# A change to a kernel

A Trainium2 kernel in Tile for eight cores. Each change is traced through the code before it is run; then its result is given, and at the end why.

## The inputs

From the reference program:

~~~python
kernel_name = 'mk_prb_d1_jaxref_r4_67fb46'
~~~

The reference program's inputs, by name, type and shape, before any split over the cores:

~~~text
L0_attn_x: bfloat16 [16, 512, 256]
L0_attn_Wq: bfloat16 [256, 256]
L0_attn_bq: bfloat16 [256]
L0_attn_Wk: bfloat16 [256, 256]
L0_attn_bk: bfloat16 [256]
L0_attn_Wv: bfloat16 [256, 256]
L0_attn_bv: bfloat16 [256]
L0_attn_Wo: bfloat16 [256, 256]
L0_attn_bo: bfloat16 [256]
L0_ffn_gate_weight: bfloat16 [16, 256]
L0_ffn_expert_up: bfloat16 [16, 256, 128]
L0_ffn_expert_down: bfloat16 [16, 128, 256]
L0_ffn_shared_up: bfloat16 [256, 512]
L0_ffn_shared_down: bfloat16 [512, 256]
~~~

## The kernel

This version passes the check below.

~~~python
import contextlib
import numpy as np
import concourse.bass as bass
from concourse import mybir
from concourse.libnrt import (
    PhysicalAddress,
    get_dma_mask_from_physical,
    logical_to_physical_core_id,
)
BF = mybir.dt.bfloat16
F32 = mybir.dt.float32
I32 = mybir.dt.int32
U16 = mybir.dt.uint16
ALU = mybir.AluOpType
ACT = mybir.ActivationFunctionType
AX = mybir.AxisListType
ENG = mybir.EngineType
N_CORES = 8
P = 128
H = 256
NT = 8
NB = 2
TPB = 4
E = 16
I = 128
PIECES = [(0, 2), (2, 4), (4, 6), (6, 7), (7, 8)]
def input_shard_spec():
    return {"L0_attn_x": (("core_a", "core_b", "hbm"), None, None)}
def _const_bf():
    r = np.zeros((P, 32), dtype=np.float32)
    for c in range(P):
        r[c, (127 - c) // 4] = 16.0 ** ((127 - c) % 4)
    return np.concatenate([np.eye(P, dtype=np.float32), r], axis=1)
def _const_f():
    tagb = (4 * (np.arange(P) // 32) * 0x1111).astype(np.float32)[:, None]
    idx = np.arange(4, dtype=np.float32)
    row = np.concatenate([3.0 - idx, idx]).astype(np.float32)
    bits = np.concatenate([3 - np.arange(4), 7 - np.arange(8)]).astype(np.int32).view(np.float32)
    row = np.concatenate([row, bits])
    return np.concatenate([tagb, np.tile(row[None, :], (P, 1))], axis=1).astype(np.float32)
def kernel(tc, ins, outs):
    nc = tc.nc
    out = outs[0]
    x = ins["L0_attn_x"]
    wq, wk, wv, wo = (ins["L0_attn_W" + c] for c in "qkvo")
    bq, bk, bv, bo = (ins["L0_attn_b" + c] for c in "qkvo")
    gate = ins["L0_ffn_gate_weight"]
    eup, edn = ins["L0_ffn_expert_up"], ins["L0_ffn_expert_down"]
    sup, sdn = ins["L0_ffn_shared_up"], ins["L0_ffn_shared_down"]
    cb_arr = _const_bf()
    cf_arr = _const_f()
    cb_d = nc.inline_tensor(cb_arr.astype(mybir.dt.np(BF)))
    cf_d = nc.inline_tensor(cf_arr)
    with contextlib.ExitStack() as es:
        wp = es.enter_context(tc.tile_pool(name="w", bufs=1))
        ap = es.enter_context(tc.tile_pool(name="a", bufs=1))
        rp = es.enter_context(tc.tile_pool(name="r", bufs=2))
        mp = es.enter_context(tc.tile_pool(name="mm", bufs=4, space=bass.MemoryType.PSUM))
        hp = es.enter_context(tc.tile_pool(name="ht", bufs=2, space=bass.MemoryType.PSUM))
        cp = es.enter_context(tc.tile_pool(name="acc", bufs=2, space=bass.MemoryType.PSUM))
        gath = ap.tile([P, N_CORES, NT, H], BF, name="gath")
        mine = ap.tile([P, NT, H], BF, name="mine")
        cc = es.enter_context(
            tc.collective(
                replica_groups=[list(range(N_CORES))], shared_outs=[gath[:]], sems=len(PIECES)
            )
        )
        es.enter_context(
            tc.manual_schedule(engines={ENG.PE, ENG.Activation, ENG.DVE, ENG.Pool, ENG.SP})
        )
        def mm(shape=(P, 512), dt=F32):
            return mp.tile(list(shape), dt, name="mm", tag="mm")
        def ht(shape=(P, 512), dt=F32):
            return hp.tile(list(shape), dt, name="ht", tag="ht")
        def acc(shape=(P, 512), dt=F32):
            return cp.tile(list(shape), dt, name="acc", tag="acc")
        xin = ap.tile([P, NT, H], BF, name="xin")
        cb = wp.tile([P, P + 32], BF, name="cb")
        cf = wp.tile([P, 21], F32, name="cf")
        wqn = wp.tile([P, 2, H], BF, name="wqn")
        wkn = wp.tile([P, 2, H], BF, name="wkn")
        won = wp.tile([P, 2, H], BF, name="won")
        wvn = wp.tile([P, 2, H], BF, name="wvn")
        gn = wp.tile([E + 1, H], BF, name="gn")
        brow = wp.tile([2, 2, H], BF, name="brow")
        bob = wp.tile([P, H], BF, name="bob")
        sun = wp.tile([P, 2, 512], BF, name="sun")
        sdw = wp.tile([P, 4, H], BF, name="sdw")
        wu = [wp.tile([P, 4, 512], BF, name=f"wu{k}") for k in range(2)]
        wd = wp.tile([P, 4, 4, H], BF, name="wd")
        def load_x(pr):
            b, n = divmod(2 * pr, TPB)
            nc.sync.dma_start(
                out=xin[:, 2 * pr : 2 * pr + 2, :],
                in_=x[b].rearrange("(p n) c -> p n c", n=TPB)[:, n : n + 2, :],
            )
        def load_w(e, dst, src):
            e.dma_start(out=dst[:], in_=src.rearrange("(k p) c -> p k c", p=P))
        nc.gpsimd.memset(brow[:], 1.0)
        load_x(0)
        nc.scalar.dma_start(out=cb[:], in_=cb_d[:, :])
        load_w(nc.scalar, wkn, wk)
        load_x(1)
        nc.sync.dma_start(out=gn[0:E, :], in_=gate[:, :])
        nc.sync.dma_start(out=gn[E : E + 1, :], in_=bv[None, :])
        load_w(nc.scalar, wqn, wq)
        load_x(2)
        load_x(3)
        nc.sync.dma_start(out=brow[0:1, 0, :], in_=bk[None, :])
        nc.sync.dma_start(out=brow[0:1, 1, :], in_=bq[None, :])
        nc.scalar.dma_start(out=cf[:], in_=cf_d[:, :])
        load_w(nc.sync, won, wo)
        load_w(nc.sync, wvn, wv)
        nc.sync.dma_start(out=bob[:], in_=bo[None, :].to_broadcast([P, H]))
        load_w(nc.sync, sun, sup)
        for k in range(2):
            nc.sync.dma_start(
                out=wu[k][:].rearrange("p b (m i) -> p (b m) i", m=4),
                in_=eup[:, k * P : (k + 1) * P, :].rearrange("e p i -> p e i"),
            )
        load_w(nc.sync, sdw, sdn)
        nc.sync.dma_start(
            out=wd[:].rearrange("p b m c -> p (b m) c"),
            in_=edn.rearrange("e p c -> p e c"),
        )
        ident = cb[:, 0:P]
        rmat = cb[:, P : P + 32]
        tagb = cf[:, 0:1]
        lohi = cf[:, 1:9]
        gidx = cf[:, 5:9]
        gbits = cf[:, 9:13].bitcast(I32)
        sbits = cf[:, 13:21].bitcast(I32)
        ones = wp.tile([P, P], BF, name="ones")
        nc.vector.memset(ones[:], 1.0)
        warm = wp.tile([P, 512], BF, name="warm")
        nc.vector.memset(warm[:], 1.0)
        neg1 = wp.tile([P, 1], F32, name="neg1")
        nc.vector.memset(neg1[:], -1.0)
        mhalf = wp.tile([P, 2], F32, name="mhalf")
        nc.gpsimd.memset(mhalf[:], -0.5)
        dmy = wp.tile([P, 1], F32, name="dmy")
        nc.scalar.activation(dmy[:], neg1[:], ACT.Exp)
        def warmup(n):
            wps = ht()
            for _ in range(n):
                nc.tensor.matmul(wps[:], ones[:], warm[:], start=True, stop=True)
        warmup(6)
        def transpose_w(src, name):
            ps = acc((P, 2, H), BF)
            for k in range(2):
                for o in range(2):
                    nc.tensor.transpose(
                        ps[:, k, o * P : (o + 1) * P], src[:, o, k * P : (k + 1) * P], ident
                    )
            dst = wp.tile([P, 2, H], BF, name=name)
            nc.scalar.copy(dst[:], ps[:])
            return dst
        st = ap.tile([P, NT, 6], F32, name="st")
        mv = ap.tile([P, NT, 2], F32, name="mv")
        vpe = ap.tile([P, NT], F32, name="vpe")
        rstd = ap.tile([P, NT], F32, name="rstd")
        nmr = ap.tile([P, NT], F32, name="nmr")
        xn = ap.tile([P, NT, H], BF, name="xn")
        xb = ap.tile([P, NT, H], F32, name="xb")
        xT = [ap.tile([P, 2, TPB * P], BF, name=f"xT{b}") for b in range(NB)]
        ke = ap.tile([P, NT, H], BF, name="ke")
        kf = ap.tile([P, NT, H], BF, name="kf")
        kps = {}
        def xTt(t, k):
            b, n = divmod(t, TPB)
            return xT[b][:, k, n * P : (n + 1) * P]
        def stats(p):
            for t in (2 * p, 2 * p + 1):
                nc.vector.bn_stats(st[:, t, :], xin[:, t, :])
            for t in (2 * p, 2 * p + 1):
                nc.vector.bn_aggr(mv[:, t, :], st[:, t, :])
            sl = slice(2 * p, 2 * p + 2)
            nc.vector.tensor_scalar(vpe[:, sl], mv[:, sl, 1], 1e-5, None, ALU.add)
            nc.gpsimd.tensor_tensor(rstd[:, sl], vpe[:, sl], mhalf[:], ALU.pow)
        def apply(p):
            t0, t1 = 2 * p, 2 * p + 1
            nc.vector.scalar_tensor_tensor(
                nmr[:, t1 : t1 + 1], mv[:, t1, 0:1], -1.0, rstd[:, t1 : t1 + 1], ALU.mult, ALU.mult
            )
            nc.vector.tensor_scalar(
                xn[:, t0, :], xin[:, t0, :], mv[:, t0, 0:1], rstd[:, t0 : t0 + 1],
                ALU.subtract, ALU.mult,
            )
            nc.scalar.activation(
                xn[:, t1, :], xin[:, t1, :], ACT.Identity,
                bias=nmr[:, t1 : t1 + 1], scale=rstd[:, t1 : t1 + 1],
            )
        lps = acc((P, NT, E))
        def transpose_x(p):
            tp = ht((P, 2, 2, P), BF)
            b, n0 = divmod(2 * p, TPB)
            for n in range(2):
                for k in range(2):
                    nc.tensor.transpose(
                        tp[:, k, n, :], xn[:, 2 * p + n, k * P : (k + 1) * P], ident
                    )
            nc.scalar.copy(
                xT[b][:, :, n0 * P : (n0 + 2) * P], tp[:].rearrange("p k n c -> p k (n c)")
            )
        def logits(p):
            for t in (2 * p, 2 * p + 1):
                for k in range(2):
                    nc.tensor.matmul(
                        lps[:, t, :], xTt(t, k), gT[:, k, 0:E], start=(k == 0), stop=(k == 1)
                    )
        def k_mm(p):
            ps = mm((P, 2, H))
            for n in range(2):
                for k in range(2):
                    nc.tensor.matmul(
                        ps[:, n, :], xTt(2 * p + n, k), wkT[:, k, :], start=(k == 0), stop=False
                    )
                nc.tensor.matmul(ps[:, n, :], ones[0:2, :], brow[:, 0, :], start=False, stop=True)
            kps[p] = ps
        def k_exp(p):
            nc.scalar.activation(ke[:, 2 * p : 2 * p + 2, :], kps[p][:], ACT.Exp, bias=neg1[:])
        def k_fin(p):
            sl = slice(2 * p, 2 * p + 2)
            nc.vector.scalar_tensor_tensor(
                kf[:, sl, :].rearrange("p n c -> p (n c)"),
                ke[:, sl, :].rearrange("p n c -> p (n c)"), 1.0,
                kps[p][:].rearrange("p n c -> p (n c)"), ALU.min, ALU.max,
            )
        stats(0)
        stats(1)
        gps = ht((P, 2, 32), BF)
        for k in range(2):
            nc.tensor.transpose(
                gps[:, k, 0 : E + 1], gn[:, k * P : (k + 1) * P], ident[0 : E + 1, 0 : E + 1]
            )
        gT = wp.tile([P, 2, E + 1], BF, name="gT")
        wkT = transpose_w(wkn, "wkT")
        nc.scalar.copy(gT[:], gps[:, :, 0 : E + 1])
        apply(0)
        transpose_x(0)
        logits(0)
        stats(2)
        apply(1)
        k_mm(0)
        transpose_x(1)
        logits(1)
        wqT = transpose_w(wqn, "wqT")
        stats(3)
        apply(2)
        k_mm(1)
        transpose_x(2)
        logits(2)
        apply(3)
        k_mm(2)
        k_exp(0)
        transpose_x(3)
        logits(3)
        k_exp(1)
        k_fin(0)
        k_fin(1)
        k_mm(3)
        T = NT
        ex = ap.tile([P, T * E], F32, name="ex")
        nc.scalar.activation(ex[:], lps[:].rearrange("p t e -> p (t e)"), ACT.Exp, scale=-1.0)
        e1 = ap.tile([P, T * E], F32, name="e1")
        nc.vector.tensor_scalar(e1[:], ex[:], 1e30, 1.0, ALU.min, ALU.add)
        sc = ap.tile([P, T * E], F32, name="sc")
        nc.vector.reciprocal(sc[:], e1[:])
        s5 = sc[:].rearrange("p (x a b) -> p x a b", a=2, b=2)
        mx = ap.tile([P, T * 4, 2], F32, name="mx")
        u = ap.tile([P, T * 4, 2], F32, name="u")
        nc.vector.tensor_tensor(mx[:], s5[:, :, :, 0], s5[:, :, :, 1], ALU.max)
        nc.vector.tensor_tensor(u[:], s5[:, :, :, 0], s5[:, :, :, 1], ALU.add)
        t1 = ap.tile([P, T * 4], F32, name="t1")
        nc.vector.tensor_tensor(t1[:], mx[:, :, 0], mx[:, :, 1], ALU.add)
        u1 = ap.tile([P, T * 4], F32, name="u1")
        nc.vector.tensor_tensor(u1[:], u[:, :, 0], u[:, :, 1], ALU.max)
        gs = ap.tile([P, T, 4], F32, name="gs")
        nc.vector.tensor_tensor(gs[:].rearrange("p t g -> p (t g)"), t1[:], u1[:], ALU.max)
        gk = ap.tile([P, T, 4], F32, name="gk")
        nc.vector.scalar_tensor_tensor(
            gk[:].bitcast(I32), gs[:].bitcast(I32), -4,
            gbits.unsqueeze(1).to_broadcast([P, T, 4]), ALU.bitwise_and, ALU.bitwise_or,
        )
        gt = ap.tile([P, T, 4, 4], F32, name="gt")
        nc.vector.tensor_tensor(
            gt[:], gk[:].unsqueeze(2).to_broadcast([P, T, 4, 4]),
            gk[:].unsqueeze(3).to_broadcast([P, T, 4, 4]), ALU.is_gt,
        )
        cnt = ap.tile([P, T, 4], F32, name="cnt")
        nc.vector.tensor_reduce(cnt[:], gt[:], AX.X, ALU.add)
        pr = ap.tile([P, T, 2, 4], F32, name="pr")
        for j in range(2):
            nc.vector.scalar_tensor_tensor(
                pr[:, :, j], cnt[:], 1.5,
                lohi[:, 4 * j : 4 * j + 4].unsqueeze(1).to_broadcast([P, T, 4]),
                ALU.is_lt, ALU.mult,
            )
        G = ap.tile([P, T, 2], F32, name="G")
        nc.vector.tensor_reduce(G[:], pr[:], AX.X, ALU.max)
        nc.vector.tensor_scalar(G[:, :, 0], G[:, :, 0], -1.0, 3.0, ALU.mult, ALU.add)
        rr = ap.tile([P, T * 2, 32], BF, name="rr")
        nc.vector.tensor_tensor(
            rr[:],
            rmat.unsqueeze(1).to_broadcast([P, T * 2, 32]),
            G[:].rearrange("p t j -> p (t j)").unsqueeze(2).to_broadcast([P, T * 2, 32]),
            ALU.mult,
        )
        tags = ap.tile([P, T, 2, 32], U16, name="tags")
        def make_tags():
            tps = ht()
            nc.tensor.matmul(
                tps[:], ones[:], rr[:].rearrange("p a q -> p (a q)"), start=True, stop=True
            )
            nc.scalar.activation(
                tags[:].rearrange("p t j q -> p (t j q)"), tps[:], ACT.Identity, bias=tagb
            )
        qT = [ap.tile([P, 2, TPB * P], BF, name=f"qT{b}") for b in range(NB)]
        qps, qes = {}, {}
        def q_mm(i):
            b, o = divmod(i, 2)
            ps = acc() if i < 2 else ht()
            for k in range(2):
                nc.tensor.matmul(
                    ps[:], wqT[:, k, o * P : (o + 1) * P], xT[b][:, k, :], start=(k == 0), stop=False
                )
            nc.tensor.matmul(
                ps[:], brow[:, 1, o * P : (o + 1) * P], warm[0:2, :], start=False, stop=True
            )
            qps[i] = ps
        def q_exp(i):
            qes[i] = ap.tile([P, TPB * P], BF, name=f"qe{i}")
            nc.scalar.activation(qes[i][:], qps[i][:], ACT.Exp, bias=neg1[:])
        def q_fin(i):
            b, o = divmod(i, 2)
            nc.vector.scalar_tensor_tensor(
                qT[b][:, o, :], qes[i][:], 1.0, qps[i][:], ALU.min, ALU.max
            )
        k_exp(2)
        k_exp(3)
        k_fin(2)
        k_fin(3)
        woT = transpose_w(won, "woT")
        q_mm(0)
        q_mm(1)
        q_mm(2)
        q_mm(3)
        for i in range(4):
            q_exp(i)
        bvr = wp.tile([P, 2, P], BF, name="bvr")
        wvo = wp.tile([P, 2, H], BF, name="wvo")
        bvo = wp.tile([P, H], F32, name="bvo")
        def fold_wvo():
            for k in range(2):
                nc.vector.tensor_copy(bvr[:, k, :], gT[:, k, E : E + 1].to_broadcast([P, P]))
            vps = mm((P, 2, H))
            for hh in range(2):
                for k in range(2):
                    nc.tensor.matmul(
                        vps[:, hh, :], wvn[:, k, hh * P : (hh + 1) * P], woT[:, k, :],
                        start=(k == 0), stop=(k == 1),
                    )
            nc.scalar.copy(wvo[:], vps[:])
            bps = mm((P, H))
            for k in range(2):
                nc.tensor.matmul(bps[:], bvr[:, k, :], woT[:, k, :], start=(k == 0), stop=(k == 1))
            nc.scalar.copy(bvo[:], bps[:])
        hs = [ap.tile([P, 4, TPB * P], BF, name=f"hs{b}") for b in range(NB)]
        def shared_up(b, f):
            ps = mm()
            for k in range(2):
                nc.tensor.matmul(
                    ps[:], sun[:, k, f * P : (f + 1) * P], xT[b][:, k, :],
                    start=(k == 0), stop=(k == 1),
                )
            nc.scalar.activation(hs[b][:, f, :], ps[:], ACT.Silu)
        mt = [ap.tile([P, 2, H + 2], BF, name=f"mt{b}") for b in range(NB)]
        gsbs, kss = {}, {}
        def kv_g(b):
            gp = mm((P, 2, H))
            for hh in range(2):
                for n in range(TPB):
                    t = b * TPB + n
                    nc.tensor.matmul(
                        gp[:, hh, :], xn[:, t, hh * P : (hh + 1) * P], kf[:, t, :],
                        start=(n == 0), stop=(n == TPB - 1),
                    )
            gsb = rp.tile([P, 2, H], BF, name="gsb")
            nc.scalar.copy(gsb[:], gp[:])
            kp = mm((P, 2))
            for dh in range(2):
                for n in range(TPB):
                    t = b * TPB + n
                    nc.tensor.matmul(
                        kp[:, dh : dh + 1], kf[:, t, dh * P : (dh + 1) * P], ones[:, 0:1],
                        start=(n == 0), stop=(n == TPB - 1),
                    )
            ks = rp.tile([P, 2], F32, name="ks")
            nc.scalar.copy(ks[:], kp[:])
            gsbs[b], kss[b] = gsb, ks
        def kv_m(b):
            gsb, ks = gsbs[b], kss[b]
            mps = mm((P, 2, H))
            for dh in range(2):
                for k in range(2):
                    nc.tensor.matmul(
                        mps[:, dh, :], gsb[:, k, dh * P : (dh + 1) * P], wvo[:, k, :],
                        start=(k == 0), stop=(k == 1),
                    )
            for dh in range(2):
                nc.vector.scalar_tensor_tensor(
                    mt[b][:, dh, 0:H], bvo[:], ks[:, dh : dh + 1], mps[:, dh, :], ALU.mult, ALU.add
                )
            nc.vector.tensor_scalar(mt[b][:, :, H], ks[:], 1e-6, None, ALU.add)
        he, hTs = {}, {}
        def up(t):
            h = rp.tile([P, 8, I], BF, name="he", tag="he", bufs=4)
            for j in range(2):
                ps = mm()
                for k in range(2):
                    nc.tensor.matmul_sparse(
                        ps[:], xTt(t, k), tags[:, t, j, :], wu[k][:],
                        start=(k == 0), stop=(k == 1),
                    )
                nc.scalar.activation(
                    h[:, 4 * j : 4 * j + 4, :].rearrange("p m i -> p (m i)"), ps[:], ACT.Silu
                )
            he[t] = h
        def attn(t):
            b, n = divmod(t, TPB)
            ps = mm((P, H + 1))
            for dh in range(2):
                nc.tensor.matmul(
                    ps[:], qT[b][:, dh, n * P : (n + 1) * P], mt[b][:, dh, 0 : H + 1],
                    start=(dh == 0), stop=(dh == 1),
                )
            rz = rp.tile([P, 1], F32, name="rz")
            nc.vector.reciprocal(rz[:], ps[:, H : H + 1])
            nc.vector.scalar_tensor_tensor(
                xb[:, t, :], ps[:, 0:H], rz[:], xb[:, t, :], ALU.mult, ALU.add
            )
        def turn(t):
            hT = rp.tile([P, 8, P], BF, name="hT", tag="hT", bufs=3)
            for j in range(2):
                ps = ht((P, 4, P))
                for m in range(4):
                    s = 4 * j + m
                    nc.tensor.matmul(ps[:, m, :], he[t][:, s, :], dg[:, t, s, :], start=True, stop=True)
                if j == 0:
                    nc.vector.tensor_copy(hT[:, 0:4, :], ps[:])
                else:
                    nc.scalar.copy(hT[:, 4:8, :], ps[:])
            hTs[t] = hT
        def down(t):
            b, n = divmod(t, TPB)
            o = acc((P, H))
            for f in range(4):
                nc.tensor.matmul(
                    o[:], hs[b][:, f, n * P : (n + 1) * P], sdw[:, f, :], start=(f == 0), stop=False
                )
            for j in range(2):
                for m in range(4):
                    nc.tensor.matmul_sparse(
                        o[:], hTs[t][:, 4 * j + m, :], tags[:, t, j, :], wd[:, :, m, :],
                        start=False, stop=(j == 1 and m == 3),
                    )
            nc.vector.tensor_tensor(mine[:, t, :], o[:], xb[:, t, :], ALU.add)
        for t in range(T):
            nc.gpsimd.tensor_tensor(xb[:, t, :], xin[:, t, :], bob[:], ALU.add)
        fold_wvo()
        for i in range(4):
            shared_up(0, i)
        kv_g(0)
        make_tags()
        kv_g(1)
        oh = ap.tile([P, T, 2, 4], F32, name="oh")
        nc.vector.tensor_tensor(
            oh[:],
            G[:].unsqueeze(3).to_broadcast([P, T, 2, 4]),
            gidx.unsqueeze(1).unsqueeze(1).to_broadcast([P, T, 2, 4]),
            ALU.is_equal,
        )
        pj = ap.tile([P, T, 2, 4, 4], F32, name="pj")
        smg = sc[:].rearrange("p (t g m) -> p t m g", g=4, m=4)
        for j in range(2):
            nc.vector.tensor_tensor(
                pj[:, :, j], oh[:, :, j, :].unsqueeze(2).to_broadcast([P, T, 4, 4]), smg, ALU.mult
            )
        c8 = ap.tile([P, T, 8], F32, name="c8")
        nc.vector.tensor_reduce(
            c8[:], pj[:].rearrange("p t j m g -> p t (j m) g"), AX.X, ALU.add
        )
        k8 = ap.tile([P, T, 8], F32, name="k8")
        nc.vector.scalar_tensor_tensor(
            k8[:].bitcast(I32), c8[:].bitcast(I32), -8,
            sbits.unsqueeze(1).to_broadcast([P, T, 8]), ALU.bitwise_and, ALU.bitwise_or,
        )
        top = ap.tile([P, T, 8], F32, name="top")
        for t in range(T):
            nc.vector.max(top[:, t, :], k8[:, t, :])
        msk = ap.tile([P, T, 8], F32, name="msk")
        nc.vector.tensor_tensor(
            msk[:], k8[:], top[:, :, 3:4].to_broadcast([P, T, 8]), ALU.is_ge
        )
        wsel = ap.tile([P, T, 8], F32, name="wsel")
        nc.vector.tensor_tensor(wsel[:], msk[:], k8[:], ALU.mult)
        ssum = ap.tile([P, T], F32, name="ssum")
        nc.vector.tensor_reduce(ssum[:], top[:, :, 0:4], AX.X, ALU.add)
        nc.vector.tensor_scalar(ssum[:], ssum[:], 1e-20, None, ALU.add)
        rs = ap.tile([P, T], F32, name="rs")
        nc.vector.reciprocal(rs[:], ssum[:])
        cw = ap.tile([P, T, 8], BF, name="cw")
        nc.vector.scalar_tensor_tensor(
            cw[:], wsel[:], 2.5, rs[:].unsqueeze(2).to_broadcast([P, T, 8]), ALU.mult, ALU.mult
        )
        dg = ap.tile([P, T, 8, P], BF, name="dg")
        for t in range(T):
            nc.gpsimd.tensor_tensor(
                dg[:, t],
                ident.unsqueeze(1).to_broadcast([P, 8, P]),
                cw[:, t, :].unsqueeze(2).to_broadcast([P, 8, P]),
                ALU.mult,
            )
        for i in range(4):
            q_fin(i)
        for i in range(4):
            shared_up(1, i)
        kv_m(0)
        kv_m(1)
        up(0)
        up(1)
        turn(0)
        for t in range(NT):
            if t + 2 < NT:
                up(t + 2)
            attn(t)
            if t + 1 < NT:
                turn(t + 1)
            down(t)
        ov = out.rearrange("(r b) (p n) c -> b p r n c", b=NB, n=TPB)
        for arm in tc.SwitchCoreId([ENG.Pool, ENG.SP], n=128):
            lg = arm.logical
            base = lg - lg % N_CORES
            rank = lg % N_CORES
            root = logical_to_physical_core_id(base, 0)
            pa = PhysicalAddress.from_phys(root)
            def mask_of(r):
                return get_dma_mask_from_physical(logical_to_physical_core_id(base + r, 0), root)
            if rank == 0:
                cc.wait_entry_barrier(synchronizes=[gath[:]])
                incs = sum(bin(mask_of(r)).count("1") for r in range(1, N_CORES))
                for q, (t0, t1) in enumerate(PIECES):
                    b, n0 = divmod(t0, TPB)
                    n1 = n0 + t1 - t0
                    nc.sync.dma_start(out=ov[b, :, 0, n0:n1, :], in_=mine[:, t0:t1, :])
                    cc.wait_inc(cc.sems[q], incs, acquire=[gath[:]])
                    nc.sync.dma_start(
                        out=ov[b, :, 1:N_CORES, n0:n1, :], in_=gath[:, 1:N_CORES, t0:t1, :]
                    )
            else:
                for q, (t0, t1) in enumerate(PIECES):
                    cc.remote_dma(
                        gath[:, rank, t0:t1, :], mine[:, t0:t1, :],
                        remote_sem=cc.sems[q], pid=pa.pnc, routing_id=pa.rid,
                        dma_engine_mask=mask_of(rank),
                    )
~~~

## The check

Each version is built for the chip and then run in the instruction-level simulator with its race detector on. The run must end, and the outputs must be finite and agree with the reference within bounds. A version can fail by a data race, a semaphore race, a deadlock, NaN or inf, wrong values, a read of memory that it has not written, or a refusal by the build. The simulator fills memory that was never written with NaN and refuses most reads of bytes that still belong to an earlier tile. Tile gives a tile its slot at its first write; tiles of one tag take their slots in the order in which the code first writes them, while other ready work may be reordered; a deadlock over slots is found when the kernel is built. The race detector takes semaphore waits and drains, with what follows from them, as order. Queue order serves between TensorE's matmuls and transposes, except in the row-tile case below; on another engine it does not order a compute instruction's write after an earlier compute instruction's read, whatever the distance. It also counts as data races, when nothing orders them, two engines on one PSUM bank and 32-partition quadrant, reads included; two matmuls from different row tiles of one tiling mode into one bank and quadrant; and two Pool instructions in which different Q7 cores both read or both write the same 16 partitions, the cores being counted from each operand's start partition. A wait on an engine's compute instruction covers its earlier compute instructions. Most reads of SBUF or PSUM bytes last written under another tensor's name are refused, padding included.

## Change 1, to the kernel above

~~~diff
--- before.py
+++ after.py
@@ -58,11 +58,15 @@
         mp = es.enter_context(tc.tile_pool(name="mm", bufs=4, space=bass.MemoryType.PSUM))
         hp = es.enter_context(tc.tile_pool(name="ht", bufs=2, space=bass.MemoryType.PSUM))
         cp = es.enter_context(tc.tile_pool(name="acc", bufs=2, space=bass.MemoryType.PSUM))
-        gath = ap.tile([P, N_CORES, NT, H], BF, name="gath")
+        gath = [
+            ap.tile([P, N_CORES, t1 - t0, H], BF, name=f"gath{q}") for q, (t0, t1) in enumerate(PIECES)
+        ]
         mine = ap.tile([P, NT, H], BF, name="mine")
         cc = es.enter_context(
             tc.collective(
-                replica_groups=[list(range(N_CORES))], shared_outs=[gath[:]], sems=len(PIECES)
+                replica_groups=[list(range(N_CORES))],
+                shared_outs=[g[:] for g in gath],
+                sems=len(PIECES),
             )
         )
         es.enter_context(
@@ -81,44 +85,44 @@
         wkn = wp.tile([P, 2, H], BF, name="wkn")
         won = wp.tile([P, 2, H], BF, name="won")
         wvn = wp.tile([P, 2, H], BF, name="wvn")
-        gn = wp.tile([E + 1, H], BF, name="gn")
+        gn = wp.tile([E, H], BF, name="gn")
+        bvn = wp.tile([1, H], BF, name="bvn")
         brow = wp.tile([2, 2, H], BF, name="brow")
         bob = wp.tile([P, H], BF, name="bob")
         sun = wp.tile([P, 2, 512], BF, name="sun")
         sdw = wp.tile([P, 4, H], BF, name="sdw")
         wu = [wp.tile([P, 4, 512], BF, name=f"wu{k}") for k in range(2)]
         wd = wp.tile([P, 4, 4, H], BF, name="wd")
-        def load_x(pr):
-            b, n = divmod(2 * pr, TPB)
+        def load_x(t0, t1):
+            b, n = divmod(t0, TPB)
             nc.sync.dma_start(
-                out=xin[:, 2 * pr : 2 * pr + 2, :],
-                in_=x[b].rearrange("(p n) c -> p n c", n=TPB)[:, n : n + 2, :],
-            )
-        def load_w(e, dst, src):
-            e.dma_start(out=dst[:], in_=src.rearrange("(k p) c -> p k c", p=P))
+                out=xin[:, t0:t1, :],
+                in_=x[b].rearrange("(p n) c -> p n c", n=TPB)[:, n : n + t1 - t0, :],
+            )
+        def load_w(dst, src):
+            nc.sync.dma_start(out=dst[:], in_=src.rearrange("(k p) c -> p k c", p=P))
         nc.gpsimd.memset(brow[:], 1.0)
-        load_x(0)
-        nc.scalar.dma_start(out=cb[:], in_=cb_d[:, :])
-        load_w(nc.scalar, wkn, wk)
-        load_x(1)
-        nc.sync.dma_start(out=gn[0:E, :], in_=gate[:, :])
-        nc.sync.dma_start(out=gn[E : E + 1, :], in_=bv[None, :])
-        load_w(nc.scalar, wqn, wq)
-        load_x(2)
-        load_x(3)
-        nc.sync.dma_start(out=brow[0:1, 0, :], in_=bk[None, :])
-        nc.sync.dma_start(out=brow[0:1, 1, :], in_=bq[None, :])
-        nc.scalar.dma_start(out=cf[:], in_=cf_d[:, :])
-        load_w(nc.sync, won, wo)
-        load_w(nc.sync, wvn, wv)
+        nc.gpsimd.dma_start(out=brow[0:1, 0, :], in_=bk[None, :])
+        nc.gpsimd.dma_start(out=brow[0:1, 1, :], in_=bq[None, :])
+        load_x(0, 2)
+        nc.sync.dma_start(out=cb[:], in_=cb_d[:, :])
+        load_x(2, 4)
+        load_w(wkn, wk)
+        load_x(4, 8)
+        nc.sync.dma_start(out=gn[:], in_=gate[:, :])
+        load_w(wqn, wq)
+        nc.sync.dma_start(out=cf[:], in_=cf_d[:, :])
+        load_w(won, wo)
+        load_w(wvn, wv)
+        load_w(sun, sup)
+        nc.sync.dma_start(out=bvn[:], in_=bv[None, :])
         nc.sync.dma_start(out=bob[:], in_=bo[None, :].to_broadcast([P, H]))
-        load_w(nc.sync, sun, sup)
         for k in range(2):
             nc.sync.dma_start(
                 out=wu[k][:].rearrange("p b (m i) -> p (b m) i", m=4),
                 in_=eup[:, k * P : (k + 1) * P, :].rearrange("e p i -> p e i"),
             )
-        load_w(nc.sync, sdw, sdn)
+        load_w(sdw, sdn)
         nc.sync.dma_start(
             out=wd[:].rearrange("p b m c -> p (b m) c"),
             in_=edn.rearrange("e p c -> p e c"),
@@ -136,28 +140,28 @@
         nc.vector.memset(warm[:], 1.0)
         neg1 = wp.tile([P, 1], F32, name="neg1")
         nc.vector.memset(neg1[:], -1.0)
-        mhalf = wp.tile([P, 2], F32, name="mhalf")
-        nc.gpsimd.memset(mhalf[:], -0.5)
         dmy = wp.tile([P, 1], F32, name="dmy")
         nc.scalar.activation(dmy[:], neg1[:], ACT.Exp)
-        def warmup(n):
-            wps = ht()
+        wps = acc()
+        def fill(n):
             for _ in range(n):
                 nc.tensor.matmul(wps[:], ones[:], warm[:], start=True, stop=True)
-        warmup(6)
-        def transpose_w(src, name):
-            ps = acc((P, 2, H), BF)
+        fill(7)
+        def transpose_w(src, name, eng):
+            ps = ht((P, 2, H), BF)
             for k in range(2):
                 for o in range(2):
                     nc.tensor.transpose(
                         ps[:, k, o * P : (o + 1) * P], src[:, o, k * P : (k + 1) * P], ident
                     )
             dst = wp.tile([P, 2, H], BF, name=name)
-            nc.scalar.copy(dst[:], ps[:])
+            if eng is nc.vector:
+                eng.tensor_copy(dst[:], ps[:])
+            else:
+                eng.copy(dst[:], ps[:])
             return dst
         st = ap.tile([P, NT, 6], F32, name="st")
         mv = ap.tile([P, NT, 2], F32, name="mv")
-        vpe = ap.tile([P, NT], F32, name="vpe")
         rstd = ap.tile([P, NT], F32, name="rstd")
         nmr = ap.tile([P, NT], F32, name="nmr")
         xn = ap.tile([P, NT, H], BF, name="xn")
@@ -175,8 +179,7 @@
             for t in (2 * p, 2 * p + 1):
                 nc.vector.bn_aggr(mv[:, t, :], st[:, t, :])
             sl = slice(2 * p, 2 * p + 2)
-            nc.vector.tensor_scalar(vpe[:, sl], mv[:, sl, 1], 1e-5, None, ALU.add)
-            nc.gpsimd.tensor_tensor(rstd[:, sl], vpe[:, sl], mhalf[:], ALU.pow)
+            nc.gpsimd.tensor_scalar(rstd[:, sl], mv[:, sl, 1], 1e-5, -0.5, ALU.add, ALU.pow)
         def apply(p):
             t0, t1 = 2 * p, 2 * p + 1
             nc.vector.scalar_tensor_tensor(
@@ -199,9 +202,16 @@
                     nc.tensor.transpose(
                         tp[:, k, n, :], xn[:, 2 * p + n, k * P : (k + 1) * P], ident
                     )
-            nc.scalar.copy(
-                xT[b][:, :, n0 * P : (n0 + 2) * P], tp[:].rearrange("p k n c -> p k (n c)")
-            )
+            xps[p] = tp
+        xps = {}
+        def copy_xT(p, eng):
+            b, n0 = divmod(2 * p, TPB)
+            dst = xT[b][:, :, n0 * P : (n0 + 2) * P]
+            src = xps[p][:].rearrange("p k n c -> p k (n c)")
+            if eng is nc.vector:
+                eng.tensor_copy(dst, src)
+            else:
+                eng.copy(dst, src)
         def logits(p):
             for t in (2 * p, 2 * p + 1):
                 for k in range(2):
@@ -228,37 +238,41 @@
             )
         stats(0)
         stats(1)
-        gps = ht((P, 2, 32), BF)
+        wkT = transpose_w(wkn, "wkT", nc.scalar)
+        fill(2)
+        gps = ht((P, 2, E), BF)
         for k in range(2):
-            nc.tensor.transpose(
-                gps[:, k, 0 : E + 1], gn[:, k * P : (k + 1) * P], ident[0 : E + 1, 0 : E + 1]
-            )
-        gT = wp.tile([P, 2, E + 1], BF, name="gT")
-        wkT = transpose_w(wkn, "wkT")
-        nc.scalar.copy(gT[:], gps[:, :, 0 : E + 1])
+            nc.tensor.transpose(gps[:, k, :], gn[:, k * P : (k + 1) * P], ident[0:E, 0:E])
+        gT = wp.tile([P, 2, E], BF, name="gT")
+        nc.scalar.copy(gT[:], gps[:])
+        fill(1)
         apply(0)
         transpose_x(0)
-        logits(0)
+        copy_xT(0, nc.scalar)
+        fill(2)
         stats(2)
         apply(1)
+        transpose_x(1)
+        copy_xT(1, nc.scalar)
+        logits(0)
         k_mm(0)
-        transpose_x(1)
-        logits(1)
-        wqT = transpose_w(wqn, "wqT")
         stats(3)
         apply(2)
+        transpose_x(2)
+        copy_xT(2, nc.scalar)
+        logits(1)
         k_mm(1)
-        transpose_x(2)
+        wqT = transpose_w(wqn, "wqT", nc.vector)
+        apply(3)
+        transpose_x(3)
+        k_exp(0)
+        copy_xT(3, nc.vector)
         logits(2)
-        apply(3)
+        fill(1)
+        logits(3)
         k_mm(2)
-        k_exp(0)
-        transpose_x(3)
-        logits(3)
-        k_exp(1)
+        k_mm(3)
         k_fin(0)
-        k_fin(1)
-        k_mm(3)
         T = NT
         ex = ap.tile([P, T * E], F32, name="ex")
         nc.scalar.activation(ex[:], lps[:].rearrange("p t e -> p (t e)"), ACT.Exp, scale=-1.0)
@@ -319,7 +333,7 @@
         qps, qes = {}, {}
         def q_mm(i):
             b, o = divmod(i, 2)
-            ps = acc() if i < 2 else ht()
+            ps = ht() if i < 2 else acc()
             for k in range(2):
                 nc.tensor.matmul(
                     ps[:], wqT[:, k, o * P : (o + 1) * P], xT[b][:, k, :], start=(k == 0), stop=False
@@ -336,23 +350,25 @@
             nc.vector.scalar_tensor_tensor(
                 qT[b][:, o, :], qes[i][:], 1.0, qps[i][:], ALU.min, ALU.max
             )
-        k_exp(2)
-        k_exp(3)
-        k_fin(2)
-        k_fin(3)
-        woT = transpose_w(won, "woT")
-        q_mm(0)
-        q_mm(1)
-        q_mm(2)
-        q_mm(3)
+        for p in range(1, 4):
+            k_exp(p)
+        for i in range(4):
+            q_mm(i)
         for i in range(4):
             q_exp(i)
+        for p in range(1, 4):
+            k_fin(p)
+        woT = transpose_w(won, "woT", nc.vector)
         bvr = wp.tile([P, 2, P], BF, name="bvr")
         wvo = wp.tile([P, 2, H], BF, name="wvo")
         bvo = wp.tile([P, H], F32, name="bvo")
         def fold_wvo():
+            rps = mm((P, 2, P))
             for k in range(2):
-                nc.vector.tensor_copy(bvr[:, k, :], gT[:, k, E : E + 1].to_broadcast([P, P]))
+                nc.tensor.matmul(
+                    rps[:, k, :], bvn[:, k * P : (k + 1) * P], ones[0:1, :], start=True, stop=True
+                )
+            nc.vector.tensor_copy(bvr[:], rps[:])
             vps = mm((P, 2, H))
             for hh in range(2):
                 for k in range(2):
@@ -360,11 +376,11 @@
                         vps[:, hh, :], wvn[:, k, hh * P : (hh + 1) * P], woT[:, k, :],
                         start=(k == 0), stop=(k == 1),
                     )
-            nc.scalar.copy(wvo[:], vps[:])
+            nc.vector.tensor_copy(wvo[:], vps[:])
             bps = mm((P, H))
             for k in range(2):
                 nc.tensor.matmul(bps[:], bvr[:, k, :], woT[:, k, :], start=(k == 0), stop=(k == 1))
-            nc.scalar.copy(bvo[:], bps[:])
+            nc.vector.tensor_copy(bvo[:], bps[:])
         hs = [ap.tile([P, 4, TPB * P], BF, name=f"hs{b}") for b in range(NB)]
         def shared_up(b, f):
             ps = mm()
@@ -547,20 +563,20 @@
             def mask_of(r):
                 return get_dma_mask_from_physical(logical_to_physical_core_id(base + r, 0), root)
             if rank == 0:
-                cc.wait_entry_barrier(synchronizes=[gath[:]])
+                cc.wait_entry_barrier(synchronizes=[g[:] for g in gath])
                 incs = sum(bin(mask_of(r)).count("1") for r in range(1, N_CORES))
                 for q, (t0, t1) in enumerate(PIECES):
                     b, n0 = divmod(t0, TPB)
                     n1 = n0 + t1 - t0
                     nc.sync.dma_start(out=ov[b, :, 0, n0:n1, :], in_=mine[:, t0:t1, :])
-                    cc.wait_inc(cc.sems[q], incs, acquire=[gath[:]])
+                    cc.wait_inc(cc.sems[q], incs, acquire=[gath[q][:]])
                     nc.sync.dma_start(
-                        out=ov[b, :, 1:N_CORES, n0:n1, :], in_=gath[:, 1:N_CORES, t0:t1, :]
+                        out=ov[b, :, 1:N_CORES, n0:n1, :], in_=gath[q][:, 1:N_CORES]
                     )
             else:
                 for q, (t0, t1) in enumerate(PIECES):
                     cc.remote_dma(
-                        gath[:, rank, t0:t1, :], mine[:, t0:t1, :],
+                        gath[q][:, rank], mine[:, t0:t1, :],
                         remote_sem=cc.sems[q], pid=pa.pnc, routing_id=pa.rid,
                         dma_engine_mask=mask_of(rank),
                     )
~~~

### Trace

**Step 1. Hunks in diff order.**
- `gath` becomes five tiles `gath0..4`; `shared_outs` lists them all.
- `gn` shrinks to [16, 256]; a new `bvn` [1, 256] takes `bv`. Loads move from the Activation queue to SP, and the two `brow` row loads move to Pool.
- `mhalf`, `vpe` and `warmup` go. `wps` becomes an `acc` tile written by `fill`. `transpose_w` takes `ht` instead of `acc`, with a chosen copy engine.
- `stats` uses one Pool `tensor_scalar` with add and pow.
- `transpose_x` is split from `copy_xT`; `xps` holds the PSUM tiles.
- The prologue is reordered; `k_exp(1)` and `k_fin(1)` move later.
- `q_mm` swaps tags: i = 0, 1 take `ht`; i = 2, 3 take `acc`.
- `k_exp(1..3)`, `q_mm`, `q_exp`, `k_fin(1..3)` now come before `woT`, which is copied by DVE.
- `fold_wvo` builds `bvr` with K=1 matmuls in an `mm` tile; its copies are all on DVE.
- The output phase uses `gath[q]`.

**Step 2. The gather tiles.** Per partition the old tile is 8·8·256·2 = 32768 bytes. The new ones are 8192, 8192, 8192, 4096 and 4096, the same sum. For q=0, `gath[q][:, rank]` is [128, 2, 256], as is `mine[:, 0:2, :]`. For q=2 (t 4..6), `b`=1, `n0`=0, `n1`=2, and the read `gath[2][:, 1:8]` is [128, 7, 2, 256], matching `ov[1, :, 1:8, 0:2, :]`. For q=4 (7, 8), `n0`=3, `n1`=4, with one token tile on each side. Slot 0 is neither written nor read. Each piece keeps its own semaphore and increment count, and `acquire=[gath[q][:]]` names exactly the tile read afterwards.

**Step 3. Loads.** `load_x(4, 8)` gives b=1, n=0 and `n : n + 4`, the whole second batch. `load_x(0, 2)` and `load_x(2, 4)` cover batch 0, so all eight tiles of `xin` are written. Are `brow` rows written in a safe order? `memset(brow[:], 1.0)` precedes both DMAs in code and the same tile is named, so Tile's write-after-write tracking adds the semaphore. `bvn` is written by its DMA before the `rps` matmul reads it.

**Step 4. Pool statistics.** `nc.gpsimd.tensor_scalar(rstd[:, sl], mv[:, sl, 1], 1e-5, -0.5, ALU.add, ALU.pow)` has SBUF operands only, so the ban on Pool in PSUM is not touched. It computes (var + 1e-5)^-0.5, the former value. `mv[:, sl, 1]` comes from `bn_aggr` just above.

**Step 5. `acc` slots, two banks.** First writes in code order: `wps` (fill(7)), `lps` (logits(0)), `q_mm(2)`, `q_mm(3)`. `wps` is last used in the `fill(1)` ahead of `logits(3)` and has no reader, so it frees on TensorE completion. `lps` is read by the `ex` activation, which is issued before the q work. Both q tiles therefore find slots without needing later work.

**Step 6. `mm` slots, four banks.** `k_mm(0..3)` take all four. The next is `rps` in `fold_wvo`, which needs `k_exp(0)` and `k_fin(0)`, both issued earlier. `vps` and `bps` wait for `k_fin(1)` and `k_fin(2)`, which also stand ahead on DVE. This tag closes.

**Step 7. `ht` slots, two banks.** First writes in code order:
1. `wkT` PSUM, freed by an Activation copy.
2. `gps`, freed by the `gT` copy.
3. `tp` for p=0 takes the `wkT` slot.
4. `tp` for p=1 takes the `gps` slot.
5. `tp` for p=2 needs `copy_xT(0, nc.scalar)`, issued earlier.
6. `wqT` PSUM needs `copy_xT(1, nc.scalar)`, issued earlier.
7. `tp` for p=3 needs `copy_xT(2, nc.scalar)`, issued earlier.
8. `q_mm(0)` needs the DVE `wqT` copy, issued earlier.
9. `q_mm(1)` needs `copy_xT(3, nc.vector)`, issued earlier.
10. `woT` PSUM, from `transpose_w(won, "woT", nc.vector)`.

Who frees a slot for number 10? `qps[0]` and `qps[1]` hold both banks. Each has two readers: `q_exp(i)` reads `qps[i][:]`, and `q_fin(i)` reads it again through `qes[i][:], 1.0, qps[i][:], ALU.min, ALU.max`. The `q_exp` calls come before `woT`. The `q_fin` loop is unchanged and stands after the `dg` loop, far below `fold_wvo`, `shared_up(0, i)` and both `kv_g` calls.

**Step 8. Does that wait close into a cycle?** The kernel enters `tc.manual_schedule` for PE, Activation, DVE, Pool and SP, whose name points to engines following written order; its body is not printed. On DVE that order is: `k_fin(1..3)`, the `woT` `tensor_copy`, the `bvr`, `wvo` and `bvo` copies, the routing work, then `q_fin(0)`. The `woT` copy needs the four `won` transposes on TensorE. Those need an `ht` bank, whose release needs `q_fin(0)`, behind the `woT` copy on DVE. VectorE's queue is strict FIFO, as the Trainium skill's "PSUM — Partial Sum Buffer" says, so once queued, `q_fin(0)` cannot pass it. The loop is: TensorE transposes wait for `q_fin(0)`; `q_fin(0)` waits behind the DVE `woT` copy; that copy waits for the transposes.

**Step 9. Was this loop present before?** In the earlier version `woT` took an `acc` bank ahead of `q_mm(0)`, and Activation copied it. `make_tags` did take `ht` while `q_mm(2)` and `q_mm(3)` held both banks, but its reader is an Activation instruction, and nothing before `q_fin` on DVE read `tags`. TensorE merely stalled until DVE arrived. Now DVE itself stands in front of its own release. The `wvo` copy also depends on `woT`, so the same block shows again in `fold_wvo`.

**Step 10. Could reordering rescue it?** `q_fin(0)` depends only on `q_exp(0)` and `qps[0]`, so a scheduler free to hoist it over the `woT` copy would break the loop. The explicit manual schedule of DVE makes that unlikely. Its implementation is not printed, which leaves the only doubt.

**Step 11. Remaining places.** The `rps` matmul has K=1: lhsT `bvn` [1, 128] and rhs `ones[0:1, :]`, giving `bv` broadcast along the free axis, as before. `rps` and `vps` occupy separate banks. `copy_xT` covers [128, 2, 256] on both sides. `gT` is read only on 0:E now. No value fault appears.

**Step 12. Weighing.** The arithmetic, shapes and collective indices hold. The one fault is the `ht` ring: `q_mm(0)` and `q_mm(1)` pin both banks until a DVE instruction that follows the DVE copy of the next `ht` tile. In written order this is met on every run, and it should surface at build as a slot deadlock.

Verdict before the run: it deadlocks (chance of passing: 7 in 100).

### Result

The version was refused by the build.

~~~text
AssertionError: tensor_scalar on nc.gpsimd: op0=add and op1=pow must each be one of bypass, add, subtract, mult, max, min, is_equal, is_gt, is_ge, is_le, is_lt, the Pool engine's TENSOR_SCALAR op set (neuron-cc: NCC_IXCG966 "Instruction engine check failed (Pool)"; a bit-vector op pair is a Vector-engine-only form there, NCC_IBIR766). not_equal and the bit-vector ops run on nc.vector.tensor_scalar; divide, pow, mod and abs_max on neither engine's tensor_scalar
~~~

## Why change 1 failed

Another version passed the same check. Against the failing version:

~~~diff
--- before.py
+++ after.py
@@ -140,6 +140,8 @@
         nc.vector.memset(warm[:], 1.0)
         neg1 = wp.tile([P, 1], F32, name="neg1")
         nc.vector.memset(neg1[:], -1.0)
+        mhalf = wp.tile([P, 2], F32, name="mhalf")
+        nc.gpsimd.memset(mhalf[:], -0.5)
         dmy = wp.tile([P, 1], F32, name="dmy")
         nc.scalar.activation(dmy[:], neg1[:], ACT.Exp)
         wps = acc()
@@ -147,8 +149,8 @@
             for _ in range(n):
                 nc.tensor.matmul(wps[:], ones[:], warm[:], start=True, stop=True)
         fill(7)
-        def transpose_w(src, name, eng):
-            ps = ht((P, 2, H), BF)
+        def transpose_w(src, name, eng, bank=ht):
+            ps = bank((P, 2, H), BF)
             for k in range(2):
                 for o in range(2):
                     nc.tensor.transpose(
@@ -162,6 +164,7 @@
             return dst
         st = ap.tile([P, NT, 6], F32, name="st")
         mv = ap.tile([P, NT, 2], F32, name="mv")
+        vpe = ap.tile([P, NT], F32, name="vpe")
         rstd = ap.tile([P, NT], F32, name="rstd")
         nmr = ap.tile([P, NT], F32, name="nmr")
         xn = ap.tile([P, NT, H], BF, name="xn")
@@ -179,7 +182,8 @@
             for t in (2 * p, 2 * p + 1):
                 nc.vector.bn_aggr(mv[:, t, :], st[:, t, :])
             sl = slice(2 * p, 2 * p + 2)
-            nc.gpsimd.tensor_scalar(rstd[:, sl], mv[:, sl, 1], 1e-5, -0.5, ALU.add, ALU.pow)
+            nc.vector.tensor_scalar(vpe[:, sl], mv[:, sl, 1], 1e-5, None, ALU.add)
+            nc.gpsimd.tensor_tensor(rstd[:, sl], vpe[:, sl], mhalf[:], ALU.pow)
         def apply(p):
             t0, t1 = 2 * p, 2 * p + 1
             nc.vector.scalar_tensor_tensor(
@@ -358,7 +362,7 @@
             q_exp(i)
         for p in range(1, 4):
             k_fin(p)
-        woT = transpose_w(won, "woT", nc.vector)
+        woT = transpose_w(won, "woT", nc.vector, mm)
         bvr = wp.tile([P, 2, P], BF, name="bvr")
         wvo = wp.tile([P, 2, H], BF, name="wvo")
         bvo = wp.tile([P, H], F32, name="bvo")
~~~

The refusal is about one instruction form. The change replaces a DVE `tensor_scalar` and a Pool `tensor_tensor` with `nc.gpsimd.tensor_scalar(rstd[:, sl], mv[:, sl, 1], 1e-5, -0.5, ALU.add, ALU.pow)`. The message checks op0 and op1 separately against the Pool engine's TENSOR_SCALAR op set. `add` is in that list and `pow` is not, and the message adds that `pow` runs on neither engine's `tensor_scalar`. The first such call is in `stats(0)`, which the code writes ahead of the first write to any `ht` tile, and the message names no slot. The rule comes from the message; no skill page lists that op set.

The repair restores `mhalf`, its memset, `vpe`, the DVE add and `nc.gpsimd.tensor_tensor(rstd[:, sl], vpe[:, sl], mhalf[:], ALU.pow)`. That removes the illegal instruction and computes the same power in a form that passes, so it is a cure. In the first kernel, `pow` stood only in that `tensor_tensor`, which is what protected it.

The repair also moves `woT` from `ht` to `mm`, where the trace found a slot cycle. The message does not speak of that cycle, and whether it would have stopped the build next is not run.

On a chip. The build refuses this version, so no program exists and nothing reaches a chip.

The trace in hindsight. Step 4 went wrong. It quoted the failing line and tested only the memory: "SBUF operands only, so the ban on Pool in PSUM is not touched", then the arithmetic. That Pool's `tensor_scalar` takes `pow` was assumed. The diff showed the move from a `tensor_tensor` with a constant tile `mhalf` to a two-op `tensor_scalar`, and every other `tensor_scalar` printed uses only add, subtract, mult or min. That oddity was a reason to doubt the op, though only the tool's op list settles it. Step 12's "The one fault is the `ht` ring" is therefore false too: the refused op is a fault outside that ring, and the build stopped on it, not on the slot deadlock of the verdict.

The second suspicion, steps 7 to 9, is not in the passing version: `woT` takes an `mm` bank there. The repair agrees with the trace's reading, but no run shows the deadlock. In step 7, bank reuse was listed correctly. Step 6's `mm` sequence ran `rps`, `vps`, `bps`; in the passing version `woT` comes ahead of them and waits for `k_fin(0)`, issued earlier.

To carry over. When a change moves arithmetic to another instruction form on an engine, check each ALU op against that form's op set on that engine; legal memory operands and a legal op in `tensor_tensor` do not make the same op legal in `tensor_scalar`.
